# A change to a kernel

A Trainium2 kernel in raw Bass. Each change is traced through the code before it is run; then its result is given, and at the end why.

## The inputs

From the reference program:

~~~python
kernel_name = 'mk_hybrid_d1_jaxref_r8_3c020f'
~~~

The reference program's inputs, by name, type and shape:

~~~text
L0_attn_a_hidden_states: float32 [4, 512, 128]
L0_attn_a_rms1_w: float32 [128]
L0_attn_a_rms2_w: float32 [128]
L0_attn_a_in_proj_w: float32 [128, 512]
L0_attn_a_conv_w: float32 [256, 1, 4]
L0_attn_a_conv_b: float32 [256]
L0_attn_a_x_proj_w: float32 [256, 96]
L0_attn_a_dt_proj_w: float32 [64, 256]
L0_attn_a_dt_proj_b: float32 [256]
L0_attn_a_A_log: float32 [256, 16]
L0_attn_a_D_skip: float32 [256]
L0_attn_a_out_proj_w: float32 [256, 128]
L0_attn_a_router_w: float32 [128, 8]
L0_attn_a_Wg: float32 [8, 128, 512]
L0_attn_a_Wu: float32 [8, 128, 512]
L0_attn_a_Wd: float32 [8, 512, 128]
L0_attn_b_W_dq: float32 [64, 128]
L0_attn_b_W_uq: float32 [128, 64]
L0_attn_b_W_dkv: float32 [64, 128]
L0_attn_b_W_uk: float32 [128, 64]
L0_attn_b_W_uv: float32 [128, 64]
L0_attn_b_W_o: float32 [128, 128]
L0_ffn_w_gate: int32 [384, 128]
L0_ffn_w_up: int32 [384, 128]
L0_ffn_w_down: int32 [128, 384]
~~~

## The kernel

This version passes the check below. Parts that the changes do not touch are left out, as marked.

~~~python
from contextlib import ExitStack
import concourse.bass as bass
from concourse import mybir
F32 = mybir.dt.float32
BF16 = mybir.dt.bfloat16
F32R = mybir.dt.float32r
I32 = mybir.dt.int32
U32 = mybir.dt.uint32
ALU = mybir.AluOpType
ACT = mybir.ActivationFunctionType
AX = mybir.AxisListType.X
P = 128
EPS = 1e-5
NEG = -1.0e38
class Chain:
    def __init__(self, eng, sem):
        self.eng, self.sem, self.n = eng, sem, 0
    def link(self, ins):
        self.n += 1
        ins.then_inc(self.sem, 1)
        self.eng.wait_ge(self.sem, self.n)
def build(nc, x_in, rms1_w, rms2_w, in_proj_w, conv_w, conv_b, x_proj_w, dt_proj_w, dt_proj_b,
          A_log, D_skip, out_proj_w, router_w, Wg, Wu, Wd, W_dq, W_uq, W_dkv, W_uk, W_uv, W_o,
          w_gate, w_up, w_down, out):
    NB, L, D = x_in.shape
    NT = NB * L // P
    TB = L // P
    DI = in_proj_w.shape[1] // 2
    CT = DI // P
    NS = A_log.shape[1]
    DC = conv_w.shape[2]
    RK = dt_proj_w.shape[0]
    NE, _, FF = Wg.shape
    FT = FF // P
    HID = w_gate.shape[0]
    HT = HID // P
    QL, KVL = W_dq.shape[0], W_dkv.shape[0]
    NH, HS = 16, D // 16
    HG = 4
    HB = 2
    HL = HB * L
    QS = float(HS) ** -0.5
    DQ = 1.0 / 127.0
# ... lines 44 to 47 left out
    with ctx:
        def sb(name, shape, dt=F32):
            return ctx.enter_context(nc.sbuf_tensor(name, shape, dt))
        def sem(name):
            return ctx.enter_context(nc.semaphore(name))
        ps = ctx.enter_context(nc.psum_tensor("ps", [P, 8, 512], F32))
        def bank(k, n=1):
            return ps[:, k, :] if n == 1 else ps[:, k:k + n, :]
        x = sb("x", [P, NT, D])
        r = sb("r", [P, NT, D])
        NROW = D + 2
# ... lines 59 to 81 left out
        LATE = 16 * L
        SPARE = 32
        HIDDEN_AT = 32 * 1024 - SPARE
        LATE_AT = HIDDEN_AT + 2 * HT * L
        ARENA = LATE_AT + LATE
        arena = sb("arena", [P, ARENA])
        at = [0]
# ... lines 89 to 118 left out
        xc = carve([CT, HL])
        zs = carve([CT, HL])
        delta = carve([CT, HL])
        dx = carve([CT, HL])
# ... lines 123 to 129 left out
        at[0] = scan_from
        RING, STATES, SUMS, BS = 3, 3, 4, 3
# ... lines 132 to 134 left out
        at[0] = max(at[0], v_to)
# ... lines 136 to 142 left out
        TH = NT // 2
        NBLK = TH * 2 + NE - 1
        YR = 4
        CH = (0, 3, 8, 13, 18, NBLK)
# ... lines 147 to 162 left out
        at[0] = ARENA - 3 * NE * FF
        xip = carve([HB, CT, L + 4])
        dts = carve([HB, L])
        at[0] = ARENA - 3 * NE * FF
# ... lines 167 to 177 left out
        at[0] = 0
        QR = 7 * HS
        MR = QR + 3
        SL = 3
# ... lines 182 to 187 left out
        qq = carve([SL, NH // 2, L], BF16)
# ... lines 189 to 196 left out
        at[0] = 11 * 1024 - SPARE
        kz = carve([SL, 2, NH // 2, L], BF16)
# ... lines 199 to 201 left out
        at[0] = HIDDEN_AT
# ... lines 203 to 210 left out
        at[0] = moe_from
# ... lines 212 to 214 left out
        at[0] = rows_at
        xg0 = carve([NBLK, NROW])
        at[0] = rows_at + (2 * 3 * L) // 2 + 2 * L + L
# ... lines 218 to 226 left out
        NTOK = HB * L
        moe_rows = [nc.dram_tensor(f"moe_rows{h}", [NBLK * P, NROW], F32).ap() for h in range(2)]
        moe_out = [nc.dram_tensor(f"moe_out{h}", [2 * (NTOK + NBLK * P), D], F32).ap() for h in range(2)]
        def kslot(b):
            return (SL - 1 - b) % SL
        s_x = [sem(f"x_loaded{b}") for b in range(NB)]
# ... lines 233 to 267 left out
        s_dl = sem("delta_ready")
        s_dx = sem("dx_ready")
# ... lines 270 to 334 left out
        s_s1 = sem("scores_q_major")
        s_mx = sem("row_max_ready")
        s_m3 = sem("max_parts_ready")
        s_mt = sem("max_transposed")
        s_mr = sem("max_rows_ready")
        s_mp = [[sem(f"max_rows_placed{b}_{q}") for q in range(2)] for b in range(NB)]
        s_s2 = sem("scores_k_major")
        s_ex = sem("exp_done")
        s_pv = sem("pv_done")
        s_ot = sem("o_copied")
        s_ott = sem("o_transposed")
        s_yn = sem("attn_divided")
        s_ya = sem("attn_added")
        block = ctx.enter_context(nc.Block())
        def wait(eng, s, n):
            if not isinstance(n, int) or n > 0:
                eng.wait_ge(s, n)
        def tiles(b):
            return slice(TB * b, TB * b + TB)
        max_rows = bank(7).bitcast(BF16)[0:6 * (NH // 4), 0:L]
        def ffn_input(p, b):
            return (xT[:, 0, :], xT[:, 1, :], xE[:, 0:L], xT[:, 0, :])[b] if p else h2T[:, b, :]
        def o_bank(b, qt):
            return 6 if b == NB - 1 and qt % 2 else 7
        def tiles_of(h):
            return slice(2 * TB * h, 2 * TB * h + 2 * TB)
        def state_of(b, n):
            return b * NS + n
        ON_POOL, POOL_LAG, SUM_LAG = (0, 3, 6, 9, 12), 2, 2
        NST = NB * NS
        on_pool = [g for g in range(NST) if g % NS in ON_POOL and g // NS != HB]
        on_dve = [g for g in range(NST) if g not in on_pool]
        sums = []
        for g in range(NST):
            if g - SUM_LAG in on_pool:
                sums.append(g - SUM_LAG)
            if g in on_dve:
                sums.append(g)
        def pool_count(g):
            return len([p for p in on_pool if p <= g])
        def dve_count(g):
            return len([d for d in on_dve if d <= g])
        def mamba_in(h, c):
            return h2T[:, HB + c, :] if h else xT[:, c, :]
        loads = [(w1c[:, :], rms1_w.rearrange("(p o) -> p o", o=1)),
                 (w2c[:, :], rms2_w.rearrange("(p o) -> p o", o=1)),
                 (ipw[:, :], in_proj_w), (dtw[0:RK, :], dt_proj_w), (rw[:, :], router_w),
                 (convw[:, :, :], conv_w.rearrange("(e p) o k -> p e (o k)", p=P)),
                 (aneg[:, :, :], A_log.rearrange("(e p) n -> p e n", p=P)),
                 (opw[:, :, :], out_proj_w.rearrange("(e p) d -> p e d", p=P))]
        loads += [(dst[:, e:e + 1], src[e * P:e * P + P].rearrange("(p o) -> p o", o=1))
                  for e in range(CT) for dst, src in ((convb, conv_b), (dtb, dt_proj_b), (dsk, D_skip))]
        loads.append((xpw[:, :, :], x_proj_w.rearrange("(e p) n -> p e n", p=P)))
        def turn(rows, cols=P):
            turn.n += 1
            k = [turn.n - 1 - g.start for g in PREPS if g.start < turn.n <= g.stop][0]
            return ps[0:rows, 7, k * P:k * P + cols]
        turn.n = 0
        PREPS = [slice(0, 4), slice(4, 8), slice(8, 11), slice(11, 14), slice(14, 15), slice(15, 17)]
        prep = []
        for src, dst in ((0, wgT), (1, wuT), (2, None)):
            for t in range(HT):
                cs = slice(t * P, t * P + P)
                prep.append((turn(P), wflt[:, src, cs], ident[:], True,
                             wdT[:, t, :] if dst is None else dst[:, cs], 0))
        n0 = len(prep)
        prep += [(turn(QL), auq[:, 0:QL], ident[:], True, auqT[0:QL, :], 0),
                 (turn(P), ao[:, :], ident[:], True, aoT[:, :], 0),
                 (turn(P), adq[0:QL, :], auqT[0:QL, :], False, wqq[:], n0 + 1),
                 (turn(P), auqT[0:QL, :], adq[0:QL, :], False, aqqT[:, :], n0 + 1),
                 (turn(KVL), auv[:, 0:KVL], aoT[:, :], False, av[0:KVL, :], n0 + 2),
                 (turn(KVL), auk[:, 0:KVL], aqqT[:, :], False, akT[0:KVL, :], n0 + 4),
                 (turn(P), adkv[0:KVL, :], akT[0:KVL, :], False, mT[:], n0 + 6),
                 (turn(P), adkv[0:KVL, :], av[0:KVL, :], False, vx[:], n0 + 5)]
        NPREP = len(prep)
        turns = (((0, 0, 0), (0, 2, P)), ((1, 0, 0), (1, 2, P)), ((0, 1, 0), (1, 1, 2 * P)), ((0, 3, 0),), ((1, 3, 0),))
        TURNS = len(turns)
        PAIRS, UNITS, LAG = NH // 2, (NH // 4) * TB, 2
        HP = PAIRS // 2
        uses = {"qk": "qk_rest", "o_turn": "o_add"}
        PATTERN = (("maxima", 0, "use", "maxima", 1, "maxima", "values", "short"),
# ... lines 416 to 420 left out
        steps, later, use = [], [], []
# ... lines 422 to 461 left out
        last = NB - 1
# ... lines 463 to 479 left out
        NITEM = len(items)
        before = [("o_turn", last, 0), ("o_turn", last, 1)] + later
# ... lines 482 to 486 left out
        def item(*what):
            return items.index(what)
        def tile_number(p, b, f):
            return (p * NB + b - 2) * HT + f
        assert PREPS[-1].stop == NPREP
        def attend(parts, events):
            for name, *args in events:
                if name in parts:
                    parts[name](*args)
        @block.sync
        def _(sp):
# ... lines 498 to 519 left out
            def load_blocks(h):
                sp.wait_ge(s_op, NB)
                sp.wait_ge(s_sc[h], 16 * 2 * TH)
                for q in range(len(CH) - 1):
                    sp.dma_start(xg[h][:, CH[q]:CH[q + 1], :],
                                 moe_rows[h][CH[q] * P:CH[q + 1] * P, :].rearrange("(b p) d -> p b d", p=P)
                                 ).then_inc(s_xg[h][q], 16)
            def load_outputs(b):
                h, c = divmod(b, HB)
                for k in range(YR):
                    sp.wait_ge(s_yst[k], 16 * len([i for i in range(NBLK * (h + 1)) if i % YR == k]))
                sp.dma_start(got[b], moe_out[h][2 * c * L:2 * (c + 1) * L, :].rearrange(
                    "(j p k) d -> p j k d", p=P, k=2)).then_inc(s_ga[b], 16)
            load_blocks(0)
            load_blocks(1)
            def place_ones(b):
                sp.wait_ge(s_rows, 1)
                sp.wait_ge(s_kz, b + 1)
                for r in range(2):
                    sp.dma_start(kz[64 * r + QR:64 * r + MR, kslot(b), r, :, :],
                                 onesr[0:3, :].unsqueeze(1).to_broadcast([3, PAIRS, L])).then_inc(s_ones[b], 16)
            def place_zeros(b):
                if b == 2:
                    sp.wait_ge(s_fu, tile_number(0, NB - 1, HT - 1) + 1)
                for r in range(2):
                    sp.dma_start(qq[64 * r + QR:64 * r + 64, b % SL, :, :],
                                 zeror[0:64 - QR, :].unsqueeze(1).to_broadcast([64 - QR, PAIRS, L])
                                 ).then_inc(s_qz[b], 16)
            def place(b, w, parts):
                g = kslot(b) if w else b % SL
                for n, part in enumerate(((0, 0, 1, 0, 2, 1, 1), (0, 1, 0, 2, 0, 1, 2))[w]):
                    if part in parts:
                        for r in range(2):
                            rows = slice(64 * r + HS * n, 64 * r + HS * n + HS)
                            sp.dma_start(kz[rows, g, r, :, :] if w else qq[rows, g, :, :],
                                         qp[64 * r:64 * r + 64, w, part, :]).then_inc(s_qk[b][w], 16)
            def place_first(b, w):
                if b >= SL:
                    sp.wait_ge(s_s2, 2 * UNITS * (b - SL + 1))
                if w == 0 and b:
                    if b < SL:
                        place_ones(b)
                    place_zeros(b)
                sp.wait_ge(s_qh, 2 * b + w + 1)
                place(b, w, (0,))
            def place_rest(b, w):
                sp.wait_ge(s_qp, 2 * (2 * b + w) + 2)
                place(b, w, (1, 2))
# ... lines 568 to 582 left out
        def _(pool):
            G = nc.gpsimd
# ... lines 585 to 598 left out
            for q in range(3):
                ch.link(G.affine_select(out=selr[:, :], in_=selr[:, :], compare_op=ALU.not_equal, fill=1.0,
                                        base=-2 * NS * q, pattern=[[-1, 2 * NS]], channel_multiplier=1))
            G.memset(onesq[:, :], 1.0)
            ch.link(G.memset(tri[:, :], 1.0))
# ... lines 604 to 609 left out
            ch.link(G.iota(iota_p[:, :], pattern=[[P, NE]], base=0, channel_multiplier=0,
                           allow_small_or_imprecise_dtypes=True))
            pool.sem_inc(s_const, 1)
            for c in range(HB):
                for j in range(TB):
# ... lines 615 to 619 left out
            asked = [0]
            def powers(col, width):
                asked[0] += 1
                pool.wait_ge(s_var, asked[0])
                G.tensor_tensor(small[:, 2, col:col + width], small[:, 1, col:col + width],
                                neghalf[:, col:col + width], ALU.pow).then_inc(s_rstd, 1)
            for h in range(HB):
                powers(2 * TB * h, 2 * TB)
                powers(2 * TB * h, 2 * TB)
            pool.wait_ge(s_aw, 16 * 9)
            G.tensor_copy(wflt[:, :, :], wint[:, :, :]).then_inc(s_wflt, 1)
            def scatter(h, t, k):
                pool.wait_ge(s_sl, h + 1)
                pool.wait_ge(s_zf, 32)
                G.indirect_dma_start(moe_rows[h], bass.IndirectOffsetOnAxis(ap=slotu[:, h, k, t:t + 1], axis=0),
                                     nbr[:, t // TB, t % TB, :], None).then_inc(s_sc[h], 16)
            def put_block(i):
                h, k = divmod(i, NBLK)
                pool.wait_ge(s_yb, i + 1)
                pool.wait_ge(s_dst, h + 1)
                G.indirect_dma_start(moe_out[h], bass.IndirectOffsetOnAxis(ap=target[:, h, k:k + 1], axis=0),
                                     yb[:, i % YR, :], None).then_inc(s_yst[i % YR], 16)
            for h in range(HB):
                pool.wait_ge(s_dl, HB * h + 1)
                G.tensor_tensor(dx[:, :, 0:L], delta[:, :, 0:L], xc[:, :, 0:L], ALU.mult).then_inc(s_dx, 1)
                pool.wait_ge(s_dx, HB * h + HB)
                for c in range(HB):
                    cs = slice(c * L, c * L + L)
                    for n in range(NS):
                        g = state_of(HB * h + c, n)
                        pool.wait_ge(s_bs, g + 1)
                        if g < RING:
                            pool.wait_ge(s_zf, 32)
                        wait(pool, s_scan, CT * (g - RING + 1))
                        G.tensor_tensor(dBx[:, g % RING, :, :], dx[:, :, cs],
                                        bs[:, g % BS, :].unsqueeze(1).to_broadcast([P, CT, L]),
                                        ALU.mult).then_inc(s_dbx, 1)
                        p = g - POOL_LAG
                        if p in on_pool:
                            m = pool_count(p)
                            pool.wait_ge(s_cp, m)
                            pool.wait_ge(s_scan, CT * p + CT)
                            k = sums.index(p)
                            wait(pool, s_ys, k - SUMS + 1)
                            G.tensor_tensor(hC[:, k % SUMS, :, :], hst[:, p % STATES, :, :],
                                            cp[:, :].unsqueeze(1).to_broadcast([P, CT, L]),
                                            ALU.mult).then_inc(s_hp, 1)
                        j = c * NS + n - 2
                        if h and 0 <= j < 2 * TH:
                            scatter(0, j // 2, j % 2)
                powers(2 * TB * h, 2 * TB)
            def clear_keys(b):
                G.memset(kz[:, kslot(b), :, :, :].rearrange("p r j l -> p (r j l)").bitcast(F32), 0.0).then_inc(s_kz, 1)
            def clear_values(b):
                v1 = vv[:, b].rearrange("p t h w -> p (t h) w")
                ch.link(G.memset(v1, 0.0))
                G.memset(v1[:, :, HS:HS + 1], 1.0).then_inc(s_vpad, 1)
            pool.wait_ge(s_op, NB)
            G.memset(onesr[:, :], 1.0)
            G.memset(zeror[:, :], 0.0).then_inc(s_rows, 1)
            def norm(b):
                powers(TB * b, TB)
            def add_output(b, qt):
                pool.wait_ge(s_yn, b * TB + qt + 1)
                G.tensor_tensor(x[:, TB * b + qt, :], x[:, TB * b + qt, :], yn[:, qt, :], ALU.add).then_inc(s_ya, 1)
            def split_qk(b, w):
                n = 2 * b + w
                pool.wait_ge(s_qr, n + 1)
                if b:
                    pool.wait_ge(s_qk[b - 1][w], 16 * 14)
                G.tensor_copy(qp[:, w, 1, :], qr[:, w, :]).then_inc(s_qp, 1)
                pool.wait_ge(s_qp, 2 * n + 1)
                G.tensor_tensor(qp[:, w, 2, :], qr[:, w, :], qp[:, w, 1, :], ALU.subtract).then_inc(s_qp, 1)
            def split_max(b, q):
                k, n = b % 2, 2 * b + q
                pool.wait_ge(s_mx, (2 * b + q + 1) * HP * TURNS)
                wait(pool, s_mt, n - 3)
                js = slice(HP * q, HP * q + HP)
                src, rest = nm[:, k, :, :, js], nr[:, k, :, :, js]
                first, second, third = (m3[:, k, q, :, :, c, :] for c in range(3))
                ch.link(G.tensor_copy(first, src))
                ch.link(G.tensor_tensor(rest, src, first, ALU.subtract))
                ch.link(G.tensor_copy(second, rest))
                G.tensor_tensor(third, rest, second, ALU.subtract).then_inc(s_m3, 1)
            parts = dict(norm=norm, f_norm=lambda p, b: norm(b), qk_rest=split_qk, split_max=split_max,
                         o_add=add_output)
            for i in range(2 * NBLK):
                if i:
                    put_block(i - 1)
                if i >= X_FROM and i < X_FROM + TH:
                    for k in range(2):
                        pool.wait_ge(s_h2, HB + (i - X_FROM) // TB + 1)
                        scatter(1, i - X_FROM, k)
                if i == 18:
                    pool.wait_ge(s_wpc, NPREP)
                    clear_keys(0)
                if 20 <= i < 20 + NB - 1:
                    clear_values(i - 20)
                attend(parts, in_moe.get(i, []))
            put_block(2 * NBLK - 1)
            pool.wait_ge(s_fd, 2)
            clear_values(NB - 1)
            pool.wait_ge(s_u2, NITEM)
            clear_keys(1)
            attend(parts, ramp_first)
            pool.wait_ge(s_cb, NB)
            clear_keys(2)
            attend(parts, steps[len(ramp_first):] + last_ffn)
        @block.scalar
        def _(act):
            S = nc.scalar
# ... lines 731 to 736 left out
            def mamba_input(h, c, k):
                act.wait_ge(s_tr, HB * h + c + 1)
                S.activation(mamba_in(h, c), bank(k), ACT.Copy, scale=w1c[:, 0:1]).then_inc(s_xT, 1)
            for c in range(HB):
                mamba_input(0, c, c)
            def moe_input(b):
                act.wait_ge(s_tr2, b + 1)
                S.activation(h2T[:, b, :], bank((4, 5, 7, 7)[b]), ACT.Copy, scale=w2c[:, 0:1]).then_inc(s_h2T, 1)
            def logits(h):
                act.wait_ge(s_rt, h + 1)
                S.copy(wtok[:, tiles_of(h), :],
                       ps[:, 7 * h, 0:2 * TB * NE].rearrange("p (t e) -> p t e", e=NE)).then_inc(s_rx, 1)
            def router_exp(h):
                act.wait_ge(s_rs2, h + 1)
                S.activation(wtok[:, tiles_of(h), :], wtok[:, tiles_of(h), :], ACT.Exp).then_inc(s_re, 1)
            for h in range(HB):
# ... lines 753 to 778 left out
                for c in range(HB):
                    b = HB * h + c
                    act.wait_ge(s_pj, b + 1)
                    S.copy(dts[0:RK, c, :], ps[0:RK, (4, 0)[c], :]).then_inc(s_dts, 1)
                S.preload_act_table_set("natural_log_exp_and_others")
                if h:
# ... lines 785 to 790 left out
                def copy_b(g):
                    act.wait_ge(s_bps, g + 1)
                    wait(act, s_dbx, g - BS + 1)
                    S.copy(bs[:, g % BS, :], bank(4 + g % 2)).then_inc(s_bs, 1)
                def copy_c(g):
                    act.wait_ge(s_cps, g + 1)
                    wait(act, s_hp, pool_count(g) - 1)
                    S.copy(cp[:, :], bank(2 + g % 2)).then_inc(s_cp, 1)
                def decay(g, n, c, e):
                    wait(act, s_scan, CT * (g - 1) + e + 1)
                    S.activation(bank(6 + e), delta[:, e, c * L:c * L + L], ACT.Exp,
                                 scale=aneg[:, e, n:n + 1]).then_inc(s_da, 1)
# ... lines 803 to 805 left out
                for c in range(HB):
                    act.wait_ge(s_dl, HB * h + c + 1)
                    for n in range(NS):
                        g = state_of(HB * h + c, n)
# ... lines 810 to 815 left out
            def prep_copies(q):
                act.wait_ge(s_wp, PREPS[q].stop)
                for n, (src, _, _, _, dst, _) in list(enumerate(prep))[PREPS[q]]:
                    if n in (NPREP - 2, NPREP - 6):
                        S.activation(dst.rearrange("p (r d j) -> p j r d", r=2, d=HS),
                                     src.rearrange("p (j r d) -> p j r d", r=2, d=HS), ACT.Copy,
                                     scale=QS if n == NPREP - 2 else 1.0).then_inc(s_wpc, 1)
                    else:
                        S.copy(dst, src).then_inc(s_wpc, 1)
            S.preload_act_table(ACT.Silu)
            def turn(b):
                act.wait_ge(s_at, b + 1)
                wait(act, s_av, b)
                S.copy(xA[:, 0:L], bank(7)).then_inc(s_axT, 1)
            def first_part(b, w):
                act.wait_ge(s_aq, 2 * b + w + 1)
                if b:
                    act.wait_ge(s_qk[b - 1][w], 16 * 14)
                S.copy(qp[:, w, 0, :], bank(7)).then_inc(s_qh, 1)
            def vals(b):
                act.wait_ge(s_av, b + 1)
                act.wait_ge(s_vpad, b + 1)
                S.copy(vv[:, b, :, :, 0:HS], bank(7).rearrange("p (t h d) -> p t h d", t=TB, d=HS)).then_inc(s_vv, 1)
            def place_max(b, q):
                n = 2 * b + q
                act.wait_ge(s_mt, n + 1)
                if b:
                    act.wait_ge(s_mp[b - 1][q], 32)
                S.copy(mrow[0:6 * HP, q, :], max_rows).then_inc(s_mr, 1)
                act.wait_ge(s_mr, n + 1)
                for r in range(2):
                    act.dma_start(qq[64 * r + QR:64 * r + MR, b % SL, HP * q:HP * q + HP, :],
                                  mrow[3 * HP * r:3 * HP * (r + 1), q, :]).then_inc(s_mp[b][q], 16)
            def exps(c, q):
                kt = c % TB
                if q == 0:
                    wait(act, s_pv, c - 1)
                act.wait_ge(s_s2, 2 * c + q + 1)
                S.activation(pt[:, c % 2, 2 * q:2 * q + 2, kt * P:L], ps[:, 2 * q:2 * q + 2, kt * P:L],
                             ACT.Exp).then_inc(s_ex, 1)
            def outputs(c):
                if c % TB == TB - 1:
                    b, n = c // UNITS, c // TB
                    act.wait_ge(s_pv, c + 1)
                    wait(act, s_ott, b * TB)
                    S.copy(ot[:, n % 4, :], bank(6)).then_inc(s_ot, 1)
            def f_turn(p, b):
                act.wait_ge(s_ft, p * NB + b + 1)
                S.copy(ffn_input(p, b), bank(7)).then_inc(s_fxT, 1)
            parts = dict(f_turn=f_turn, turn=turn, qk=first_part, vals=vals, place_max=place_max, scores=exps, values=outputs,
                         h2turn=lambda c: moe_input(HB + c), route=lambda: logits(1), top_a=lambda: router_exp(1), prep=prep_copies)
            def tile_silu(n):
                act.wait_ge(s_fg, n + 1)
                wait(act, s_fh, n - 1)
                S.activation(fsg[:, n % 2, :], bank(n % 2), ACT.Silu, scale=DQ).then_inc(s_fs, 1)
            def ramp_tile(b, f):
                tile_silu(tile_number(0, b, f))
                if (b, f) == (NB - 1, HT - 1):
                    S.preload_act_table(ACT.Exp)
            parts["tile"] = ramp_tile
            def block_input(i):
                act.wait_ge(s_xt, i + 1)
                if i > 1:
                    act.wait_ge(s_u2, item("block", i - 2) + 1)
                S.activation(xh[:, i % 2, :], ps[:, 5, 0:P], ACT.Copy,
                             scale=w2c[:, 0:1]).then_inc(s_xh, 1)
# ... lines 882 to 916 left out
        def _(dve):
            V = nc.vector
            ch = Chain(dve, s_dch)
            count = {"var": 0}
            def moments(src, b, n=TB):
                t0 = TB * b
                for j in range(n):
                    last = V.bn_stats(stats[:, t0 + j, :], src[:, t0 + j, :])
                ch.link(last)
                for j in range(n):
                    last = V.bn_aggr(mv[:, t0 + j, :], stats[:, t0 + j, :])
                ch.link(last)
            def power(n):
                count["var"] += 1
                n.then_inc(s_var, 1)
                dve.wait_ge(s_rstd, count["var"])
            def normalise(dst, src, t, rcol):
                return V.tensor_scalar(dst, src, mv[:, t, 0:1], rcol, ALU.subtract, ALU.mult)
# ... lines 935 to 973 left out
            def top_a(h):
                sl = tiles_of(h)
                dve.wait_ge(s_rx, h + 1)
                ch.link(V.tensor_reduce(m8[:, sl], wtok[:, sl, :], AX, ALU.max))
                V.tensor_tensor(wtok[:, sl, :], wtok[:, sl, :], m8[:, sl].unsqueeze(2).to_broadcast([P, TH, NE]),
                                ALU.subtract).then_inc(s_rs2, 1)
# ... lines 980 to 1000 left out
            def find_slots(h, ranks):
                dve.wait_ge(s_rk, h + 1)
                tot = ranks[:, TH, :]
                ch.link(V.tensor_tensor(scmp[:, 0:NE, :], tot.unsqueeze(2).to_broadcast([P, NE, NE]),
                                        iota_p[:, :].unsqueeze(1).to_broadcast([P, NE, NE]), ALU.is_gt))
                ch.link(V.tensor_reduce(nblk[:, :], scmp[:, 0:NE, :], AX, ALU.add))
                ch.link(V.tensor_tensor_scan(incl[:, :], ones8[:, :], nblk[:, :], 0.0, ALU.mult, ALU.add))
                V.tensor_tensor(scmp[:, :, :], incl[:, :].unsqueeze(1).to_broadcast([P, NBLK, NE]),
                                iota_b[:, :].unsqueeze(2).to_broadcast([P, NBLK, NE]), ALU.is_le)
                ch.link(V.tensor_tensor(excl[:, :], incl[:, :], nblk[:, :], ALU.subtract))
                V.tensor_reduce(ebk[:, h, :], scmp[:, :, :], AX, ALU.add)
                last = V.tensor_copy(nbr[:, :, :, D + 1:D + 2].rearrange("p c j o -> p (c j o)"), ridf[:, 0, :])
                ch.link(V.scalar_tensor_tensor(slots[:, :, :], excl[:, :].unsqueeze(1).to_broadcast([P, TH, NE]), float(P),
                                               ranks[:, 0:TH, :], ALU.mult, ALU.add))
                for k in range(2):
                    last = V.tensor_tensor(sprod[:, k], req[:, k], slots[:, :, :], ALU.mult)
                ch.link(last)
                V.tensor_scalar(ebt[:, h, :], ebk[:, h, :], float(NE - 1), None, ALU.min).then_inc(s_eb, 1)
                ch.link(V.tensor_reduce(slotf[:, :, :], sprod[:, :, :, :], AX, ALU.add))
                V.tensor_copy(slotu[:, h, :, :], slotf[:, :, :]).then_inc(s_sl, 1)
            def rank_bank(h):
                return ps[:, (1, 7)[h], 0:(TH + 1) * NE].rearrange("p (t e) -> p t e", e=NE)
            input_norm(1)
            for h in range(HB):
                for c in range(HB):
                    b = HB * h + c
                    dve.wait_ge(s_xi, 2 * b + 2)
                    acc = v[:, c, 1, :]
                    V.tensor_scalar(acc, xip[:, c, 1, 1:1 + L], convw[:, 1, 0:1], None, ALU.mult).then_inc(s_cc, 1)
                    for k in range(1, DC):
                        dve.wait_ge(s_cc, (DC - 1) * b + k)
                        V.scalar_tensor_tensor(acc, xip[:, c, 1, 1 + k:1 + k + L], convw[:, 1, k:k + 1], acc,
                                               ALU.mult, ALU.add).then_inc(s_cd if k == DC - 1 else s_cc, 1)
                if h:
                    top_a(h - 1)
                for c in range(HB):
                    b = HB * h + c
                    cs = slice(c * L, c * L + L)
                    rows = slice(RK, RK + 2 * NS)
                    src = ps[rows, (4, 0)[c], :]
                    dve.wait_ge(s_pj, b + 1)
                    ch.link(V.tensor_copy(bcp[rows, c, 0, :], src))
                    ch.link(V.tensor_tensor(bcr[rows, c, :], src, bcp[rows, c, 0, :], ALU.subtract))
                    V.tensor_copy(bc3[0:2 * NS, cs], bcp[rows, c, 0, :])
                    ch.link(V.tensor_copy(bcp[rows, c, 1, :], bcr[rows, c, :]))
                    V.tensor_copy(bc3[2 * NS:4 * NS, cs], bcp[rows, c, 1, :])
                    V.tensor_tensor(bc3[rows, cs], bcr[rows, c, :], bcp[rows, c, 1, :],
                                    ALU.subtract).then_inc(s_bc3, 1)
                for c in range(HB):
                    b = HB * h + c
                    for e in range(CT):
                        dve.wait_ge(s_dtp, 2 * b + e + 1)
                        last = V.tensor_scalar(v[:, c, e, :], bank((2, 6)[c] + e), dtb[:, e:e + 1], None, ALU.add)
                    ch.link(last)
                    V.scalar_tensor_tensor(u[:, c, :, :], v[:, c, :, :], -1.0, v[:, c, :, :],
                                           ALU.mult, ALU.min).then_inc(s_v, 1)
                if h:
                    top_b(h - 1)
                for c in range(HB):
                    b = HB * h + c
                    dve.wait_ge(s_u, b + 1)
                    V.scalar_tensor_tensor(delta[:, :, c * L:c * L + L], v[:, c, :, :], 0.0, u[:, c, :, :],
                                           ALU.max, ALU.add).then_inc(s_dl, 1)
                dve.wait_ge(s_dl, HB * h + HB)
                V.tensor_tensor(dx[:, :, L:HL], delta[:, :, L:HL], xc[:, :, L:HL], ALU.mult).then_inc(s_dx, 1)
                if h:
                    find_slots(h - 1, rank_bank(h - 1))
                def scan(g, e):
                    dve.wait_ge(s_da, CT * g + e + 1)
                    if e == 0:
                        dve.wait_ge(s_dbx, g + 1)
                        if g >= STATES:
                            if g - STATES in on_pool:
                                dve.wait_ge(s_hp, pool_count(g - STATES))
                            else:
                                dve.wait_ge(s_hc, dve_count(g - STATES))
                    V.tensor_tensor_scan(hst[:, g % STATES, e, :], bank(6 + e), dBx[:, g % RING, e, :], 0.0,
                                         ALU.mult, ALU.add).then_inc(s_scan, 1)
                def weigh(g):
                    if g in on_pool:
                        return
                    k = sums.index(g)
                    dve.wait_ge(s_cps, g + 1)
                    dve.wait_ge(s_scan, CT * g + CT)
                    wait(dve, s_ys, k - SUMS + 1)
                    V.tensor_tensor(hC[:, k % SUMS, :, :], hst[:, g % STATES, :, :],
                                    bank(2 + g % 2).unsqueeze(1).to_broadcast([P, CT, L]), ALU.mult).then_inc(s_hc, 1)
                def gate(c):
                    dve.wait_ge(s_ys, state_of(HB * h + c, NS))
                    cs = slice(c * L, c * L + L)
                    V.tensor_tensor(zs[:, :, cs], bank(0, 2), zs[:, :, cs], ALU.mult).then_inc(s_yg, 1)
                for c in range(HB):
                    for n in range(NS):
                        g = state_of(HB * h + c, n)
                        scan(g, 0)
                        if c or n:
                            weigh(g - 1)
                        if c and n == 1:
                            gate(0)
                        scan(g, 1)
# ... lines 1101 to 1109 left out
                moments(r, HB * h, 2 * TB)
                ch.link(V.tensor_tensor(small[:, 3, sl], mv[:, sl, 0], mv[:, sl, 0], ALU.mult))
                ch.link(V.tensor_tensor(small[:, 3, sl], small[:, 3, sl], mv[:, sl, 1], ALU.add))
                count["var"] += 1
                V.tensor_scalar(small[:, 1, sl], small[:, 3, sl], EPS, None, ALU.add).then_inc(s_var, 1)
                def h2_norm(h, asked):
                    dve.wait_ge(s_rstd, asked)
                    if h:
                        dve.wait_ge(s_sc[0], 16 * 2 * TH)
                    for c in range(HB):
                        for j in range(TB):
                            t = TB * (HB * h + c) + j
                            last = V.tensor_scalar(nb[:, c, j, :], r[:, t, :], small[:, 2, t:t + 1], None, ALU.mult)
                        last.then_inc(s_h2, 1)
# ... lines 1124 to 1126 left out
            def targets(h):
                for q in range(len(CH) - 1):
                    dve.wait_ge(s_xg[h][q], 16)
                ch.link(V.tensor_tensor(second, xg[h][:, :, D + 1], ebk[:, h, :], ALU.not_equal))
                V.tensor_tensor(target[:, h, :], second, xg[h][:, :, D], ALU.add).then_inc(s_dst, 1)
            def add_r(b):
                V.tensor_tensor(x[:, tiles(b), :], x[:, tiles(b), :], r[:, tiles(b), :], ALU.add).then_inc(s_xr, 1)
# ... lines 1134 to 1148 left out
            def layernorm_start(b):
                sl = slice(TB * b, TB * b + TB)
                moments(x, b)
                count["var"] += 1
                V.tensor_scalar(small[:, 1, sl], mv[:, sl, 1], EPS, None, ALU.add).then_inc(s_var, 1)
            def layernorm_end(b, k, done):
                dve.wait_ge(s_rstd, count["var"])
                for j in range(TB):
                    t = TB * b + j
                    last = normalise(nb[:, k, j, :], x[:, t, :], t, small[:, 2, t:t + 1])
                last.then_inc(done, 1)
            turned = [(s_sc[1], 16 * 2 * TH)]
            def norm(b):
                dve.wait_ge(s_fa, b + 1)
                layernorm_start(b)
            def f_norm(p, b):
                if p:
                    dve.wait_ge(s_ya, TB * (b + 1))
                layernorm_start(b)
            def normalise_block(b):
                dve.wait_ge(*turned[0])
                layernorm_end(b, b % 2, s_an)
                turned[0] = (s_at, b + 1)
            def f_normalise(p, b):
                dve.wait_ge(*turned[0])
                layernorm_end(b, b % 2, s_fn)
                turned[0] = (s_ft, p * NB + b + 1)
            def rest_part(b, w):
                dve.wait_ge(s_qh, 2 * b + w + 1)
                wait(dve, s_qp, 2 * (2 * b + w - 2) + 2)
                V.tensor_tensor(qr[:, w, :], bank(7), qp[:, w, 0, :], ALU.subtract).then_inc(s_qr, 1)
            def maxima(b, j, n):
# ... lines 1181 to 1191 left out
                last.then_inc(s_mx, 1)
            def finish(b, qt):
                n = b * TB + qt + 1
                dve.wait_ge(s_ott, n)
                o = bank(o_bank(b, qt)).rearrange("p (h w) -> p h w", w=32)
                V.reciprocal(rs[:, qt, :], o[:, :, HS]).then_inc(s_rs, 1)
                dve.wait_ge(s_rs, n)
                wait(dve, s_ya, n - TB)
                V.tensor_tensor(yn[:, qt, :].rearrange("p (h d) -> p h d", d=HS), o[:, :, 0:HS],
                                rs[:, qt, :].unsqueeze(2).to_broadcast([P, NH, HS]), ALU.mult).then_inc(s_yn, 1)
            parts = dict(norm=norm, normalise=normalise_block, f_norm=f_norm, f_normalise=f_normalise, qk_rest=rest_part,
                         maxima=maxima, o_add=finish, h2norm=lambda: h2_norm(1, asked_h2), top_a=lambda: top_a(1),
                         top_b=lambda: top_b(1), slots=lambda: find_slots(1, rank_bank(1)), add_r=add_r, combine=combine,
                         targets=targets)
            def block_out(i):
                dve.wait_ge(s_dn, i + 1)
                wait(dve, s_yst[i % YR], 16 * (i // YR))
                V.tensor_copy(yb[:, i % YR, :], ps[:, 6, 0:D]).then_inc(s_yb, 1)
            def hid(p, b, f):
                n = tile_number(p, b, f)
                dve.wait_ge(s_fs, n + 1)
                dve.wait_ge(s_fu, n + 1)
                if f == 0:
                    wait(dve, s_fd, p * NB + b - 1)
                V.tensor_tensor(fhh[:, b % 2, f, :], fsg[:, n % 2, :], bank(2 + n % 2), ALU.mult).then_inc(s_fh, 1)
            def down_bank(p, b):
                return 4 + b % 2 if p else (7, 7, 6, 6)[b]
            def add(p, b):
                q = p * NB + b
                dve.wait_ge(s_fd, q + 1)
                V.scalar_tensor_tensor(x[:, tiles(b), :], bank(down_bank(p, b)).rearrange("p (j d) -> p j d", j=TB),
                                       DQ * DQ, x[:, tiles(b), :], ALU.mult, ALU.add).then_inc(s_fa, 1)
            parts.update(f_add=lambda b: add(0, b), tile=lambda b, f: hid(0, b, f))
            for m, what in enumerate(items):
                dve.wait_ge(s_sg, m + 1)
                dve.wait_ge(s_u2, m + 1)
                if what[0] == "block":
                    i = what[1]
                    wait(dve, s_dn, i - 1)
                    V.tensor_tensor(hs[:, i % 2, :], sg[:, m % 2, :], bank(2 + m % 2), ALU.mult).then_inc(s_hm, 1)
                    if i:
                        block_out(i - 1)
                    attend(parts, in_moe.get(i, []))
                else:
                    b, f = what[1:]
                    wait(dve, s_fd, b)
                    V.tensor_tensor(fh0[:, f, :], sg[:, m % 2, :], bank(2 + m % 2), ALU.mult).then_inc(s_hm, 1)
            block_out(2 * NBLK - 1)
            attend(parts, steps)
# ... lines 1241 to 1249 left out
        def _(pe):
            T = nc.tensor
            def mm(o, l, rr, start=True, stop=True):
                return T.matmul(o, l, rr, start=start, stop=stop)
            pe.wait_ge(s_const, 2)
            def turn_input(h, c, k):
                pe.wait_ge(s_nb, HB * h + c + 1)
                for j in range(TB):
                    last = T.transpose(ps[:, k, j * P:j * P + P], nb[:, c, j, :], ident[:])
                last.then_inc(s_tr, 1)
            for c in range(HB):
                turn_input(0, c, c)
            def prepare(q):
                pe.wait_ge(s_wflt, 1)
                pe.wait_ge(s_aw, 16 * 9)
                wait(pe, s_wpc, PREPS[q].start)
                pe.wait_ge(s_sl, 2)
                for o, l, rr, turned, _, _ in prep[PREPS[q]]:
                    (T.transpose(o, l, rr) if turned else mm(o, l, rr)).then_inc(s_wp, 1)
            def turn_h2(b):
                pe.wait_ge(s_h2, b + 1)
                for j in range(TB):
                    last = T.transpose(ps[:, (4, 5, 7, 7)[b], j * P:j * P + P], nb[:, b % HB, j, :], ident[:])
                last.then_inc(s_tr2, 1)
            def router(h):
                pe.wait_ge(s_h2T, HB * h + HB)
                for c in range(HB):
                    for j in range(TB):
                        t = c * TB + j
                        last = mm(ps[:, 7 * h, t * NE:t * NE + NE], h2T[:, HB * h + c, j * P:j * P + P], rw[:])
                last.then_inc(s_rt, 1)
            def rank(h):
                pe.wait_ge(s_mk, h + 1)
                o = ps[:, (1, 7)[h], 0:(TH + 1) * NE]
                m = mk[:, :, :].rearrange("p t e -> p (t e)")
                mm(o, tri[:, :], m, stop=False)
                for t in range(1, TH + 1):
                    last = mm(o[:, t * NE:], onesq[:, :], m[:, 0:(TH + 1 - t) * NE], start=False, stop=(t == TH))
                last.then_inc(s_rk, 1)
            pe.wait_ge(s_w, 16 * len(loads))
            pe.wait_ge(s_dconst, 1)
            for h in range(HB):
# ... lines 1292 to 1294 left out
                for c in range(HB):
                    banks = ((2, 3, 4, 5), (6, 7, 0, 1))[c]
                    for m in range(4):
                        mm(bank(banks[m]), ipw[:, m * P:m * P + P], mamba_in(h, c)).then_inc(s_ip, 1)
                for c in range(HB):
                    b = HB * h + c
# ... lines 1301 to 1328 left out
                for c in range(HB):
                    b = HB * h + c
                    pe.wait_ge(s_dts, b + 1)
                    for e in range(CT):
                        mm(bank((2, 6)[c] + e), dtw[0:RK, e * P:e * P + P], dts[0:RK, c, :]).then_inc(s_dtp, 1)
                pe.wait_ge(s_v, HB * h + HB)
                pe.wait_ge(s_bc3, HB * h + HB)
                def row(n):
                    return sel[0:96, n, :]
                def spread_b(g):
                    n, c = g % NS, g // NS % HB
                    wait(pe, s_bs, g - 1)
                    mm(bank(4 + g % 2), row(n), bc3[0:96, c * L:c * L + L]).then_inc(s_bps, 1)
                def spread_c(g):
                    n, c = g % NS, g // NS % HB
                    if g - 2 in on_pool:
                        pe.wait_ge(s_cp, pool_count(g - 2))
                    else:
                        wait(pe, s_hc, dve_count(g - 2))
                    mm(bank(2 + g % 2), row(n + NS), bc3[0:96, c * L:c * L + L]).then_inc(s_cps, 1)
                def skip(c):
                    for e in range(CT):
                        mm(bank(e), dskd[:, e, :], xc[:, e, c * L:c * L + L], stop=False)
                def ysum(g):
                    if g in on_pool:
                        pe.wait_ge(s_hp, pool_count(g))
                    else:
                        pe.wait_ge(s_hc, dve_count(g))
                    src = hC[:, sums.index(g) % SUMS, :, :]
                    for e in range(CT):
                        last = mm(bank(e), ident[:], src[:, e, :], start=False, stop=(g % NS == NS - 1))
                    last.then_inc(s_ys, 1)
                def sum_up(g):
                    if g - SUM_LAG in on_pool:
                        ysum(g - SUM_LAG)
                    if g in on_dve:
                        ysum(g)
# ... lines 1366 to 1393 left out
            def turn_last(c):
                pe.wait_ge(s_r, NB)
                wait(pe, s_h2T, HB + c)
                turn_h2(HB + c)
            def rank_last():
                pe.wait_ge(s_rx, HB)
                rank(HB - 1)
            def block_turn(i):
                h, k = divmod(i, NBLK)
                for q in range(len(CH) - 1):
                    if k == CH[q]:
                        pe.wait_ge(s_xg[h][q], 16)
                wait(pe, s_xh, i)
                T.transpose(ps[:, 5, 0:P], xg[h][:, k, 0:D], ident[:]).then_inc(s_xt, 1)
            def gate_up(i):
                pe.wait_ge(s_ws, i + 1)
# ... lines 1410 to 1417 left out
                for f in range(FT):
                    fs = slice(f * P, f * P + P)
                    last = mm(ps[:, 2 + m % 2, fs], wst[:, i % 2, 1, fs], xh[:, i % 2, :])
                last.then_inc(s_u2, 1)
            def down(i, e):
                pe.wait_ge(s_hm, item("block", i) + 1)
                wait(pe, s_yb, i)
                for f in range(FT):
                    last = mm(ps[:, 6, 0:D], hs[:, i % 2, f * P:f * P + P],
                              wde[:, bass.ds(e, 1), f * D:f * D + D].rearrange("p o d -> p (o d)"),
                              start=(f == 0), stop=(f == FT - 1))
                last.then_inc(s_dn, 1)
            bank7_read = [[(s_wpc, NPREP)]]
            def bank7(reader, count):
                for s, n in bank7_read[0]:
                    pe.wait_ge(s, n)
                bank7_read[0] = list(zip(reader, count))
            def turn(b):
                pe.wait_ge(s_an, b + 1)
                bank7((s_axT,), (b + 1,))
                for j in range(TB):
                    last = T.transpose(ps[:, 7, j * P:j * P + P], nb[:, b % 2, j, :], ident[:])
                last.then_inc(s_at, 1)
            def qk(b, w):
                bank7((s_qh, s_qr), (2 * b + w + 1,) * 2)
                pe.wait_ge(s_axT, b + 1)
                mm(bank(7), (wqq, mT)[w][:], xA[:, 0:L]).then_inc(s_aq, 1)
            def vals(b):
                bank7((s_vv,), (b + 1,))
                for j in range(TB):
                    last = mm(ps[:, 7, j * P:j * P + P], xA[:, j * P:j * P + P], vx[:])
                last.then_inc(s_av, 1)
            def maxima(b, j, n):
                if j == n == 0:
                    for w in range(2):
                        pe.wait_ge(s_qk[b][w], 16 * 14)
                    pe.wait_ge(s_qz[b], 32)
                    if b < SL:
                        pe.wait_ge(s_ones[b], 32)
                m = (b * PAIRS + j) * TURNS + n
                wait(pe, s_mx, m - 1)
                for r, qt, col in turns[n]:
                    w = (qt + 1) * P
                    last = mm(ps[:, 4 + m % 2, col:col + w], qq[:, b % SL, j, qt * P:qt * P + P],
                              kz[:, kslot(b), r, j, 0:w])
                last.then_inc(s_s1, 1)
            def place_max(b, q):
                n = 2 * b + q
                pe.wait_ge(s_m3, n + 1)
                bank7((s_mr,), (n + 1,))
                for qt in range(TB):
                    last = T.transpose(max_rows[:, qt * P:qt * P + P],
                                       m3[:, b % 2, q, qt, :, :, :].rearrange("p r c j -> p (r c j)"), identb[:])
                last.then_inc(s_mt, 1)
            def scores(c, q):
                b, u, kt = c // UNITS, c // TB % 4, c % TB
                if c == q == 0:
                    pe.wait_ge(s_fh, tile_number(0, NB - 1, HT - 1) + 1)
                if c % (UNITS // 2) == 0 and q == 0:
                    pe.wait_ge(s_mp[b][u // 2], 32)
                wait(pe, s_ex, 2 * (c - 1) + q + 1)
                for r in range(2):
                    mm(ps[:, 2 * q + r, kt * P:L], kz[:, kslot(b), r, 2 * u + q, kt * P:kt * P + P],
                       qq[:, b % SL, 2 * u + q, kt * P:L], stop=False)
                for r in range(2):
                    last = mm(ps[:, 2 * q + r, kt * P:kt * P + P], identb[:], kmask[:], start=False)
                last.then_inc(s_s2, 1)
            def values(c):
                b, u, kt = c // UNITS, c // TB % 4, c % TB
                pe.wait_ge(s_ex, 2 * c + 2)
                if c == 0:
                    pe.wait_ge(s_fa, NB)
                if kt == 0:
                    wait(pe, s_ot, c // TB)
                for g in range(4):
                    last = mm(ps[32 * g:32 * g + 32, 6, kt * P:L], vv[:, b, kt, 4 * u + g, :],
                              pt[:, c % 2, g, kt * P:L], start=(kt == 0), stop=(kt == TB - 1))
                last.then_inc(s_pv, 1)
            def finish(b, qt):
                pe.wait_ge(s_ot, 4 * (b + 1))
                if o_bank(b, qt) == 7:
                    bank7((s_yn,), (b * TB + qt + 1,))
                elif qt > 1:
                    pe.wait_ge(s_yn, b * TB + qt - 1)
                for u in range(4):
                    last = T.transpose(ps[:, o_bank(b, qt), u * P:u * P + P], ot[:, u, qt * P:qt * P + P], ident[:])
                last.then_inc(s_ott, 1)
            def f_turn(p, b):
                pe.wait_ge(s_fn, p * NB + b + 1)
                bank7((s_fxT,), (p * NB + b + 1,))
                for j in range(TB):
                    last = T.transpose(ps[:, 7, j * P:j * P + P], nb[:, b % 2, j, :], ident[:])
                last.then_inc(s_ft, 1)
            parts = dict(f_turn=f_turn, turn=turn, qk=qk, vals=vals, maxima=maxima, place_max=place_max, scores=scores,
                         values=values, o_turn=finish, h2turn=turn_last, route=lambda: router(1), rank=rank_last, prep=prepare)
            pe.wait_ge(s_wd, 16)
            pe.wait_ge(s_bs, 2 * CT * NS)
            block_turn(0)
            block_turn(1)
            def moe_tile(b, f):
                m = item("tile", b, f)
                pe.wait_ge(s_fxT, b + 1)
                wait(pe, s_sg, m - 1)
                mm(bank(m % 2), wgT[:, f * P:f * P + P], ffn_input(0, b)).then_inc(s_g, 1)
                wait(pe, s_hm, m - 1)
                mm(bank(2 + m % 2), wuT[:, f * P:f * P + P], ffn_input(0, b)).then_inc(s_u2, 1)
            def ffn_tile(p, b, f):
                n = tile_number(p, b, f)
                pe.wait_ge(s_fxT, p * NB + b + 1)
                wait(pe, s_fh, n - 1)
                mm(bank(n % 2), wgT[:, f * P:f * P + P], ffn_input(p, b)).then_inc(s_fg, 1)
                mm(bank(2 + n % 2), wuT[:, f * P:f * P + P], ffn_input(p, b)).then_inc(s_fu, 1)
            def ffn_down(p, b):
                q = p * NB + b
# ... lines 1532 to 1574 left out
_INS = ["hidden_states", "rms1_w", "rms2_w", "in_proj_w", "conv_w", "conv_b", "x_proj_w", "dt_proj_w",
        "dt_proj_b", "A_log", "D_skip", "out_proj_w", "router_w", "Wg", "Wu", "Wd"]
_INS = ["L0_attn_a_" + n for n in _INS] + ["L0_attn_b_" + n for n in
                                           ("W_dq", "W_uq", "W_dkv", "W_uk", "W_uv", "W_o")]
_INS += ["L0_ffn_" + n for n in ("w_gate", "w_up", "w_down")]
_SHAPE = (4, 512, 128)
def kernel(**inputs):
# ... lines 1582 to 1587 left out
    for name in _INS:
        a = _np.ascontiguousarray(inputs[name])
        arrays[f"in_{name}"] = a
        args.append(nc.dram_tensor(f"in_{name}", a.shape, _mybir.dt.from_np(a.dtype), kind="ExternalInput").ap())
    out = nc.dram_tensor("out_0", _SHAPE, _mybir.dt.float32, kind="ExternalOutput").ap()
# ... lines 1593 to 1596 left out
~~~

## The check

Each version is built for the chip and then run in the instruction-level simulator with its race detector on. The run must end, and the outputs must be finite and agree with the reference within bounds. A version can fail by a data race, a semaphore race, a deadlock, NaN or inf, wrong values, a read of memory that it has not written, or a refusal by the build. The simulator fills memory that was never written with NaN and refuses most reads of bytes that still belong to an earlier tile.

## Change 1, to the kernel above

~~~diff
--- before.py
+++ after.py
@@ -1458,8 +1458,9 @@
                 wait(pe, s_mx, m - 1)
                 for r, qt, col in turns[n]:
                     w = (qt + 1) * P
-                    last = mm(ps[:, 4 + m % 2, col:col + w], qq[:, b % SL, j, qt * P:qt * P + P],
-                              kz[:, kslot(b), r, j, 0:w])
+                    rows = slice(64 * r, 64 * r + MR)
+                    last = mm(ps[:, 4 + m % 2, col:col + w], qq[rows, b % SL, j, qt * P:qt * P + P],
+                              kz[rows, kslot(b), r, j, 0:w])
                 last.then_inc(s_s1, 1)
             def place_max(b, q):
                 n = 2 * b + q
@@ -1477,8 +1478,9 @@
                     pe.wait_ge(s_mp[b][u // 2], 32)
                 wait(pe, s_ex, 2 * (c - 1) + q + 1)
                 for r in range(2):
-                    mm(ps[:, 2 * q + r, kt * P:L], kz[:, kslot(b), r, 2 * u + q, kt * P:kt * P + P],
-                       qq[:, b % SL, 2 * u + q, kt * P:L], stop=False)
+                    rows = slice(64 * r, 64 * r + MR)
+                    mm(ps[:, 2 * q + r, kt * P:L], kz[rows, kslot(b), r, 2 * u + q, kt * P:kt * P + P],
+                       qq[rows, b % SL, 2 * u + q, kt * P:L], stop=False)
                 for r in range(2):
                     last = mm(ps[:, 2 * q + r, kt * P:kt * P + P], identb[:], kmask[:], start=False)
                 last.then_inc(s_s2, 1)
~~~

### Trace

1. The hunks.
- Hunk 1 (`maxima` on TensorE): the operands `qq[:, ...]` and `kz[:, ...]` become `qq[rows, ...]` and `kz[rows, ...]`, with `rows = slice(64 * r, 64 * r + MR)`. Outputs are in bank `4 + m % 2`; `s_mx` and `s_s1` are unchanged.
- Hunk 2 (`scores` on TensorE): the same cut, with outputs in banks `2 * q + r`; `s_ex`, `s_mp` and `s_s2` are unchanged. The identity matmul with `kmask` keeps 128 rows.

2. Numbers. `_SHAPE` gives D = 128, so HS = 8, QR = 7*8 = 56 and MR = 59. `rows` is 0:59 for r=0 and 64:123 for r=1. Both operands of each matmul share the slice, so K = 59 on both sides. Starts 0 and 64 are legal row positions, and 59 rows fit in a 64-row tile. Output stays at partition 0 with 128 columns of weights. The operands are legal.

3. Does the sum change? `clear_keys` zeroes the whole `kz` slot. `place` writes `kz[rows, g, r]` only at 64r+8n for n = 0..6, which is 64r..64r+55, and `place_ones` writes 64r+56..64r+58. For a given r, the other half and rows 59..63 remain zero in `kz`. The dropped products are therefore zeros times finite `qq` values. Example r=1: rows 0..63 and 123..127 are dropped, all zero keys. The values agree.

4. Are the kept bytes written before the read? `maxima` at j == n == 0 waits for `s_qk[b][w]` at 16*14 (7 parts times 2 halves), `s_qz[b]` at 32 and `s_ones[b]` at 32 for b < SL. `scores` waits for `s_mp[b][u // 2]` at 32 before using the maximum rows 56..58. The new reads are subsets of the old ones, so no new writer becomes unordered with them. The left-out lines that begin batch 0 feed the same waits.

5. The row slices also change where the matmuls sit in the array: r=0 uses row tile 0..63, r=1 uses row tile 64..127. The Trainium skill (TensorE: Matmul & The Clock Gate) states that matmuls on different row groups run concurrently, starting about 4 ns apart. Can two such matmuls meet in one bank?

6. `scores`, c=0, q=0: r=0 writes bank 0, r=1 writes bank 1. For q=1 the banks are 2 and 3. The two row tiles go to different banks. The following `identb` matmuls use all 128 rows, so they share array rows with each tile and follow in order; they add with start=False to a group whose start cleared the same bank. The next c waits for `s_ex` at 2*(c-1)+q+1, so c=1, q=0 waits for 1 and the last c likewise waits for the previous read. No meeting here.

7. `maxima`, b=0, j=0. n=0 (m=0): both entries have r=0, bank 4, columns 0:128 and 128:512, one row tile. n=1 (m=1): both r=1, bank 5. n=2 (m=2): `((0, 1, 0), (1, 1, 2 * P))`, bank 4. The first writes columns 0:256 from rows 0..58; the second writes columns 256:512 from rows 64..122. Both write all 128 partitions of bank 4, hence all four quadrants, from different row tiles.

8. Does any line separate them? `wait(pe, s_mx, m - 1)` stands before the inner loop and `then_inc(s_s1, 1)` only after it. Between the two matmuls there is no wait. Disjoint columns do not help: the Trainium skill (PSUM — Partial Sum Buffer) says two TensorE writes from different row tiles of one tiling mode into one bank and quadrant raise the collision error, and that software must order them. In-order completion does not prevent the overlap. Before the change both matmuls used all 128 rows, so they were in one row tile.

9. How often? It recurs for every j and b: j=1 has m=7 in bank 5, and the last pair b=3, j=7 has m=(31)*5+2=157, bank 5. Adjacent m alternate banks: m=1 (r=1, bank 5) against m=2 (bank 4) is separate, and m=3 waits for `s_mx` at 2, so the vector read of m=1 has finished. Only n=2 mixes tiles in a bank.

10. Other places. `values` uses column tiles with K=128 and distinct 32-partition outputs, unchanged. Semaphore counts are untouched, so no deadlock follows. The body of the vector-side `maxima` is partly left out, but it reads after `s_s1` and cannot order two matmuls inside one issue group.

11. Weighing: values, operand legality and written bytes hold. What remains is the unordered pair of writes at n=2 from row tiles 0 and 64 into one bank, present on every schedule. The forecast is a PSUM bank conflict reported in `maxima`, first at m=2; the doubt is whether the checker models row tiles within one engine's queue.

Verdict before the run: it fails with a data race (chance of passing: 33 in 100).

### Result

The version failed with a data race.

~~~text
PsumBankConflict: PSUM bank conflict (core 0): PE WRITE(ps) and the earlier PE WRITE(ps) both use PSUM bank 4, partitions 0-31, and nothing orders them: the earlier instruction is PE instruction #1084 and engine PE is only synchronized with PE instructions through #1081. PSUM collision: two Tensor Engine matmuls from different row tiles (stationary operands at SBUF partitions 0 and 64, tiling mode 64x128) write the same PSUM bank quadrant (partitions 0-127 and 0-127) without ordering. The PE array runs different row tiles of one tiling mode concurrently; on trn2 this is NRT error 1004 (PSUM_COLLISION) at 4 or more fp32 columns per matmul and silently wrong sums at 1-2 columns.
Prior Instruction I-9193 :  PE Matmult wait:S[row_max_ready]>=1 out=[dt.float32@ps_set+2048:[[4096, 128], [1, 256]]] in=[dt.bfloat16@arena_set+38848:[[88000, 59], [1, 256]], dt.bfloat16@arena_set+2048:[[88000, 59], [1, 128]]] start_tensor_calc=True stop_tensor_calc=True tile_size=(64, 128) tile_position=(0, 0) 
Current Instruction I-9194 :  PE Matmult out=[dt.float32@ps_set+2304:[[4096, 128], [1, 256]]] in=[dt.bfloat16@arena_set+5674944:[[88000, 59], [1, 256]], dt.bfloat16@arena_set+5634048:[[88000, 59], [1, 128]]] start_tensor_calc=True stop_tensor_calc=True tile_size=(64, 128) tile_position=(64, 0)  update:S[scores_q_major]++1
~~~

## Trying a fix

Steps 7 and 8 found it: I-9193 and I-9194 are the n=2 pair at m=2, elements 2048 and 2304 of bank 4, at row positions 0 and 64. The pair needs one row tile: 128 rows for n=2 supply it, without another semaphore; every other turn stays cut.

~~~diff
--- before.py
+++ after.py
@@ -1459,5 +1459,5 @@
                 for r, qt, col in turns[n]:
                     w = (qt + 1) * P
-                    rows = slice(64 * r, 64 * r + MR)
+                    rows = slice(0, P) if n == 2 else slice(64 * r, 64 * r + MR)
                     last = mm(ps[:, 4 + m % 2, col:col + w], qq[rows, b % SL, j, qt * P:qt * P + P],
                               kz[rows, kslot(b), r, j, 0:w])
~~~

With 128 rows both n=2 matmuls share one row tile, as before the change, and their extra rows are zero keys times written finite queries. Other turns use one half each, and the s_mx wait covers reuse of their bank. In scores the halves keep separate banks. The remaining risk is the step between 64-row and 128-row matmuls on one bank without a wait, as at kmask in scores; the message limits the hazard to one tiling mode, so passing is likely. Chance of passing: 85 in 100.

The patched version passed the check.

The run confirms that 128 rows for the n = 2 pair, with the other turns and `scores` still cut, pass the check; the patched version was not run on a chip. The patch cures the fault and adds no wait. It gives up the 59-row operands and the overlap of two row tiles in that turn only. The cut in `scores` was not tested alone, and no printed line shows another such pair to mend. The numbers 2048 and 2304 in the try are element offsets in `ps`, which are columns 0 and 256 of bank 4. The try's remark that the `s_mx` wait covers the reuse of a bank rests in part on the vector-side `maxima`, whose reads are left out; only its `last.then_inc(s_mx, 1)` is printed.

## Why change 1 failed

The deciding rule is that different row tiles of one tiling mode may not write one bank and quadrant unordered, whatever columns they write. It is stated by the message and by the Trainium skill (PSUM — Partial Sum Buffer). Before the change both matmuls took all 128 rows, hence one row tile, where queue order was enough. A chip would be harmed too: the skill reports error 1004 at 4 or more fp32 columns, and here each matmul writes 256.

The trace in hindsight. The forecast was right. Steps 7 and 8 decided it, and they hold. Recounted against the code, the n = 2 turn uses bank 4 at m = 2, bank 5 at m = 7, and bank 5 at (3*8+7)*5+2 = 157. Only n = 2 mixes values of r. The result settles the doubt in step 11: the checker does model row tiles within one engine's queue. Step 4 touched left-out lines for batch 0 and step 10 the left-out vector `maxima`; neither carries the finding. Step 3's claim that the cut sums agree in value is borne out by the patched version, which keeps the cut in `scores` and in the other turns of `maxima` and passed within the bounds.

To carry over. When a change narrows matmul operands to row ranges starting at different partitions, such as 0 and 64, list the PSUM bank and quadrants each matmul writes. Where two row tiles of one tiling mode meet in one bank and quadrant, look for a wait between them, since disjoint columns and queue order do not protect them.
